# A change to a kernel

A Trainium2 kernel in raw Bass. Each change is traced through the code before it is run; then its result is given, and at the end why.

## The inputs

From the reference program:

~~~python
kernel_name = 'mk_flamingo_gated_d1_seqx_r4_92af99'
~~~

The reference program's inputs, by name, type and shape:

~~~text
x: float32 [4, 512, 512]
ctx_2048: float32 [4, 512, 512]
g_xattn: float32 [1]
g_ffn: float32 [1]
L0_xattn_Wq: float32 [512, 512]
L0_xattn_bq: float32 [512]
L0_xattn_Wk: float32 [512, 512]
L0_xattn_bk: float32 [512]
L0_xattn_Wv: float32 [512, 512]
L0_xattn_bv: float32 [512]
L0_xattn_Wo: float32 [512, 512]
L0_xattn_bo: float32 [512]
L0_ffn_weight: float32 [512, 512]
L0_ffn_scale_weight: float32 [512]
L0_ffn_bias: float32 [512]
~~~

## The kernel

This version passes the check below. Parts that the changes do not touch are left out, as marked.

~~~python
from contextlib import ExitStack
import concourse.bass as bass
from concourse import mybir
F32 = mybir.dt.float32
F32R = mybir.dt.float32r
ALU = mybir.AluOpType
ACT = mybir.ActivationFunctionType
AXIS_X = mybir.AxisListType.X
P = 128
B, S, D = 4, 512, 512
H, HD = 16, 32
KC = D // P
QH = P // HD
TILES = 2
TOK = TILES * P
CHUNKS = B * S // TOK
PER_B = S // TOK
OCT = 8
OCTS = P // OCT
PAIRS = OCT // 2
HT = H * TILES
BANK = 512
GROUPS = QH
GT = TOK // GROUPS
ROUNDS_A_BANK = BANK // (2 * GROUPS * H)
POOL_OCTS = 6
ACT_TOKENS = OCT // 2
EPS = 1e-5
HI, LO = 0, 1
DMA = 16
MOVES = GROUPS * QH
WARM = (12,)
def reached(engine, semaphore, value):
    if not (isinstance(value, int) and value <= 0):
        engine.wait_ge(semaphore, value)
def gated_attention_kernel(nc, x, ctx_t, g_attn, g_ffn, wq_t, bq, wk_t, bk, wv_t, bv, wo_t, bo,
                           wf_t, scale, bf, v_scratch, out):
    stack = ExitStack()
    with stack:
        def sb(name, shape, dt=F32):
            return stack.enter_context(nc.sbuf_tensor(name, shape, dt))
        def psum(name, banks=1):
            return stack.enter_context(nc.psum_tensor(name, [P, banks * BANK], F32))
        def sem(name):
            return stack.enter_context(nc.semaphore(name))
        weights = {n: sb(f"{n}_parts", [P, 2, KC, D], F32R) for n in ("wv", "wq", "wk", "wo", "wf")}
        ident = sb("ident", [P, P])
        same_token = sb("same_token", [P, OCT])
        bq_col, bk_col = sb("bq_col", [P, KC]), sb("bk_col", [P, KC])
        bv_row, bo_row, bf_row = sb("bv_row", [P, D]), sb("bo_row", [P, D]), sb("bf_row", [P, D])
        scale_row = sb("scale_row", [P, D])
        gates = sb("gates", [P, 2])
        tanh_g = sb("tanh_g", [P, 2])
        minus_half = sb("minus_half", [P, TILES])
# ... lines 55 to 59 left out
        rstd = [sb(f"rstd{i}", [P, TILES]) for i in (1, 2)]
        ctx_raw = sb("ctx_raw", [P, KC, TOK])
        ctx_parts = sb("ctx_parts", [P, 2, KC, TOK], F32R)
        xa_parts = sb("xa_parts", [P, 2, KC, TOK], F32R)
        x2_parts = sb("x2_parts", [P, 2, KC, TOK], F32R)
        q_t, k_t = sb("q_t", [P, GROUPS, KC, GT]), sb("k_t", [P, GROUPS, KC, GT])
        v_or_norm = sb("v_or_norm", [P, TILES, D])
        v_rows = x2_norm = v_or_norm
        q_pad = sb("q_pad", [P, GROUPS, QH, KC, GT])
        k_rows = sb("k_rows", [P, QH, KC, GT])
        k_keys = sb("k_keys", [P, GT, H])
        v_keys = sb("v_keys", [P, TILES * OCTS, HD])
        turned = sb("turned", [P, OCTS, 2, 2, H])
        peak = sb("peak", [P, OCTS, 2])
        probs = sb("probs", [P, OCTS, 2, H])
        total = sb("total", [P, OCTS, 2])
        inv_total = sb("inv_total", [P, OCTS, 2])
        probs_t = sb("probs_t", [P, OCTS, HT])
        spread = sb("spread", [P, OCTS, HT, OCT])
        late = sb("late", [P, 2, TOK * KC])
        x2_spare = sb("x2_spare", [P, TILES, D])
        wf_raw = sb("wf_raw", [P, KC, D // 2])
        attn_t = late[:, 0].rearrange("p (k n) -> p k n", k=KC)
        x2 = late[:, 1].rearrange("p (t n) -> p t n", t=TILES)
        spread_flat = spread[:].rearrange("p o h t -> p (o h t)").rearrange("p (s w) -> p s w", s=2)
        w_raw = [w.rearrange("p (k n) -> p k n", k=KC) for w in (
            spread_flat[:, 0], spread_flat[:, 1], late[:].rearrange("p a n -> p (a n)"))]
        acc = [psum(f"acc{i}") for i in range(2)]
        turn_ps = [psum(f"turn_ps{i}") for i in range(2)]
        score_ps = [psum(f"score_ps{i}") for i in range(2)]
        attn_ps = psum("attn_ps", 2)
        last_tile = ((acc[1], slice(0, D // 2)), (attn_ps, slice(D // 2, D)))
        biases_in, bv_in, consts_in = sem("biases_in"), sem("bv_in"), sem("consts_in")
        gates_in, scale_in = sem("gates_in"), sem("scale_in")
        x_in, res_in, ctx_in = sem("x_in"), sem("res_in"), sem("ctx_in")
        q_moved, k_moved, k_laid = sem("q_moved"), sem("k_moved"), sem("k_laid")
        q_saved = sem("q_saved")
        k_saved = sem("k_saved")
        v_saved, v_in = sem("v_saved"), sem("v_in")
        y_saved = [sem(f"y_saved{t}") for t in range(TILES)]
        y_spare_saved = sem("y_spare_saved")
        sp_passed, dve_passed = sem("sp_passed"), sem("dve_passed")
        zeroed, consts_made, gates_done, rows_scaled = (
            sem("zeroed"), sem("consts_made"), sem("gates_done"), sem("rows_scaled"))
        w_scaled, w_hi, w_lo = sem("w_scaled"), sem("w_hi"), sem("w_lo")
        v_mm, q_mm, k_mm, o_mm, f_mm = (sem(n) for n in ("v_mm", "q_mm", "k_mm", "o_mm", "f_mm"))
        score_mm, attn_mm, x1_turned, x2_turned = (
            sem(n) for n in ("score_mm", "attn_mm", "x1_turned", "x2_turned"))
        v_out, q_out, k_out, o_out, f_out, a_out = (
            sem(n) for n in ("v_out", "q_out", "k_out", "o_out", "f_out", "a_out"))
        x1_hi, x1_lo, x2_hi, x2_lo, ctx_hi, ctx_lo, at_hi, at_lo = (
            sem(n) for n in ("x1_hi", "x1_lo", "x2_hi", "x2_lo", "ctx_hi", "ctx_lo", "at_hi", "at_lo"))
        s_turned, s_peak, s_sub, s_exp, s_total, s_inv, s_probs, s_back = (
            sem(n) for n in ("s_turned", "s_peak", "s_sub", "s_exp", "s_total", "s_inv", "s_probs", "s_back"))
        spread_dve, spread_pool, spread_act = sem("spread_dve"), sem("spread_pool"), sem("spread_act")
# ... lines 115 to 119 left out
        n_done = [sem(f"n{i}_done") for i in (1, 2)]
        res_biased, x2_biased = sem("res_biased"), sem("x2_biased")
        q_scratch = nc.dram_tensor("q_scratch", (P, KC * TOK), F32, kind="Internal").ap()
        k_scratch = nc.dram_tensor("k_scratch", (P, KC * TOK), F32, kind="Internal").ap()
        x_rows = x.rearrange("b s d -> (b s) d")
        out_rows = out.rearrange("b s d -> (b s) d")
        def tiles_of(rows, c):
            return rows[bass.ds(c * TOK, TOK), :].rearrange("(t p) n -> p t n", p=P)
        def by_rows(w):
            return w.rearrange("(k p) n -> p k n", p=P)
        W_ORDER = [("wk", wk_t, 0, (0, P, D // 2)), ("wv", wv_t, 2, (0, D // 2)), ("wq", wq_t, 1, (0, D // 2)),
                   ("wo", wo_t, 0, (0, D // 2)), ("wf", wf_t, 3, (0, D // 2))]
        WK, WV, WQ, WO, WF = range(len(W_ORDER))
        def piece(w, n, j):
            starts = (*W_ORDER[n][3], D)
            return w[:, :, starts[j]:starts[j + 1]]
        def attn_rows(t, q):
            return attn_t[HD * q:HD * (q + 1), :, GT * t:GT * (t + 1)].rearrange("p m (o e) -> p m o e", e=OCT)
        def attn_block(t, q):
            return attn_ps[HD * t:HD * (t + 1), :].rearrange("p (o q m e) -> p q m o e", q=QH, m=KC, e=OCT)[:, q]
        def raw_piece(n, j):
            if n == WF:
                return (x2_spare[:].rearrange("p t (k n) -> p (t k) n", k=KC // TILES), wf_raw[:])[j]
            return piece(w_raw[W_ORDER[n][2]], n, j)
        def pieces_to(n, j):
            return sum(len(W_ORDER[m][3]) for m in range(n)) + j + 1
        w_in = {(n, j): sem(f"{w[0]}_in{j}") for n, w in enumerate(W_ORDER) for j in range(len(w[3]))}
        block = stack.enter_context(nc.Block())
        def steps(engine, step, ahead=2):
            step(0)
            step(1)
            with engine.Fori(2, CHUNKS - ahead) as i:
                step(i)
            for i in range(CHUNKS - ahead, CHUNKS + 1):
                step(i)
        def exists(c):
            return not isinstance(c, int) or 0 <= c < CHUNKS
        def first(c):
            return isinstance(c, int) and c == 0
        def final(c):
            return isinstance(c, int) and c == CHUNKS - 1
        def late_f(c):
            return isinstance(c, int) and c == CHUNKS - 3
        def at_parts(c):
            return x2_parts if first(c) else xa_parts
        def shared_spread(c):
            return first(c) or final(c)
        def x2_of(c):
            return x2_spare if isinstance(c, int) and c == CHUNKS - 2 else x2
        def f_banks(c, t):
            if final(c) and t == TILES - 1:
                return last_tile
            if isinstance(c, int) and c >= CHUNKS - 3:
                return ((score_ps[t], slice(0, D)),)
            return ((acc[t], slice(0, D)),)
        def groups_of(c, tile, engine):
            each = GROUPS // TILES
            if not final(c):
                return range(tile * each, (tile + 1) * each) if engine == "act" else ()
            return (tile * each + (0 if engine == "act" else 1),)
        @block.sync
        def _(sp):
            def load_x(c):
                reached(sp, x1_turned, TILES * c)
                sp.sem_inc(sp_passed, 1)
                sp.dma_start(x_norm[:], tiles_of(x_rows, c)).then_inc(x_in, DMA)
            def load_res(c):
                reached(sp, o_out, TILES * c)
                sp.sem_inc(sp_passed, 1)
                sp.dma_start(x_res[:], tiles_of(x_rows, c)).then_inc(res_in, DMA)
            def load_ctx(c):
                reached(sp, ctx_lo, c)
                sp.sem_inc(sp_passed, 1)
                sp.dma_start(ctx_raw[:], ctx_t[:, bass.ds(c * TOK, TOK)].rearrange(
                    "(k p) n -> p k n", p=P)).then_inc(ctx_in, DMA)
            def save_q(c):
                sp.wait_ge(q_out, KC * (c + 1))
                reached(sp, q_moved, DMA * GROUPS * c)
                sp.sem_inc(sp_passed, 1)
                sp.dma_start(q_scratch[:], q_t[:].rearrange("p t m n -> p (t m n)")).then_inc(q_saved, DMA)
            def load_q(c):
                sp.wait_ge(q_saved, DMA * (c + 1))
                sp.sem_inc(sp_passed, 1)
                reached(sp, score_mm, 2 * c)
                for t in range(GROUPS):
                    sp.dma_start(q_pad[HD * t:HD * (t + 1), t].rearrange("p q m n -> p q (m n)"),
                                 q_scratch[:].rearrange("(q d) (t x) -> t d q x", q=QH, t=GROUPS)[t]
                                 ).then_inc(q_moved, DMA)
            def save_k(c):
                sp.wait_ge(k_out, KC * (c + 1))
                reached(sp, k_moved, DMA * GROUPS * c)
                sp.sem_inc(sp_passed, 1)
                sp.dma_start(k_scratch[:], k_t[:].rearrange("p t m n -> p (t m n)")).then_inc(k_saved, DMA)
            def load_k(c):
                sp.wait_ge(k_saved, DMA * (c + 1))
                sp.sem_inc(sp_passed, 1)
                reached(sp, k_laid, c)
                for t in range(GROUPS):
                    sp.dma_start(k_rows[HD * t:HD * (t + 1)].rearrange("p q m n -> p q (m n)"),
                                 k_scratch[:].rearrange("(q d) (t x) -> t d q x", q=QH, t=GROUPS)[t]
                                 ).then_inc(k_moved, DMA)
            def save_v(c):
                sp.wait_ge(v_out, TILES * (c + 1))
                sp.sem_inc(sp_passed, 1)
                sp.dma_start(tiles_of(v_scratch, c), v_rows[:]).then_inc(v_saved, DMA)
            def load_v(c):
                sp.wait_ge(v_saved, DMA * (c + 1))
                reached(sp, attn_mm, 2 * c)
                sp.sem_inc(sp_passed, 1)
                sp.dma_start(v_keys[:], v_scratch[bass.ds(c * TOK, TOK), :].rearrange(
                    "(o t) (g d) -> (t g) o d", t=OCT, d=HD)).then_inc(v_in, DMA)
            def save_y(c, tiles=range(TILES)):
                for t in tiles:
                    for n, (_, cols) in enumerate(f_banks(c, t)):
                        sp.wait_ge(f_out, TILES * c + t + n + 1)
                        sp.sem_inc(sp_passed, 1)
                        sp.dma_start(out_rows[bass.ds(c * TOK + P * t, P), cols], x2_of(c)[:, t, cols]
                                     ).then_inc(y_saved[t] if x2_of(c) is x2 else y_spare_saved, DMA)
            def load_w(n, j):
                _, w, slot, _ = W_ORDER[n]
                for m in range(n):
                    if W_ORDER[m][2] == slot:
                        sp.wait_ge(w_lo, pieces_to(m, len(W_ORDER[m][3]) - 1))
                sp.dma_start(raw_piece(n, j), piece(by_rows(w), n, j)).then_inc(w_in[n, j], DMA)
# ... lines 244 to 282 left out
            def sync_step(i):
# ... lines 284 to 300 left out
                if exists(i - 1) and not late_f(i - 1):
                    save_y(i - 1)
                if exists(i + 1):
                    load_v(i + 1)
                if exists(i + 3):
                    load_x(i + 3)
            steps(sp, sync_step, ahead=3)
            sp.wait_ge(v_saved, DMA * CHUNKS)
            for t in range(TILES):
                sp.wait_ge(y_saved[t], DMA * (CHUNKS - 1 + (len(last_tile) - 1 if t == TILES - 1 else 0)))
            sp.wait_ge(y_spare_saved, DMA * TILES)
        @block.tensor
        def _(pe):
            def bank_free(user, c, b):
                if user in ("v", "o", "f"):
                    pe.wait_ge({"v": v_out, "o": o_out, "f": f_out}[user], TILES * c + b + 1)
                elif user:
                    pe.wait_ge({"q": q_out, "k": k_out}[user], KC * c + 2 * (b + 1))
            def product(dst, left, right, low_ready=None, right_low_ready=None, right_low_last=False):
                mixed = ((LO, HI), (HI, LO)) if right_low_last else ((HI, LO), (LO, HI))
# ... lines 321 to 327 left out
                return last
            def rows_layer(parts, w, done, high_ready, low_ready=None, banks=lambda t: ((acc[t], slice(0, D)),),
                           tiles=range(TILES), w_low_ready=None):
                for t in tiles:
                    high_ready(t)
                    for n, (bank, cols) in enumerate(banks(t)):
                        product(bank[:, cols], lambda a, k: parts[:, a, k, P * t:P * (t + 1)],
                                lambda b, k: weights[w][:, b, k, cols],
                                (lambda: low_ready(t)) if low_ready and n == 0 else None,
                                w_low_ready if t == 0 else None, bool(w_low_ready)).then_inc(done, 1)
            def cols_layer(w, parts, done, prev, prev_c, w_new=None, low_ready=None, blocks=range(2)):
                for b in blocks:
                    bank_free(prev, prev_c, b)
                    for m in (2 * b, 2 * b + 1):
# ... lines 342 to 345 left out
                            def w_low_ready(ready=ready):
                                pe.wait_ge(w_lo, ready)
                        last = product(acc[b][:, TOK * (m % 2):TOK * (m % 2 + 1)],
                                       lambda a, k: weights[w][:, a, k, P * m:P * (m + 1)],
                                       lambda c, k: parts[:, c, k, :],
                                       w_low_ready, low_ready if m == 0 else None)
                    last.then_inc(done, 1)
            def turn(src, done, t):
                for k in range(KC):
                    last = pe.transpose(turn_ps[t][:, P * k:P * (k + 1)], src[:, t, P * k:P * (k + 1)], ident[:])
                last.then_inc(done, 1)
            def turn_x1(c, prev):
                for t in range(TILES):
                    pe.wait_ge(n_done[0], TILES * c + t + 1)
                    prev(t)
                    turn(x_norm, x1_turned, t)
            def turn_x2(c, prev, tiles=range(TILES)):
                for t in tiles:
                    pe.wait_ge(n_done[1], TILES * c + t + 1)
                    prev(t)
                    turn(x2_norm, x2_turned, t)
            def x1_read(c):
                return lambda t: pe.wait_ge(x1_lo, TILES * c + t + 1)
            def x2_read(c):
                return lambda t: pe.wait_ge(x2_lo, TILES * c + t + 1)
            def v_layer(c, prev="q", t_done=None):
                def high_ready(t):
                    if t_done and t == 1:
                        t_done()
                    bank_free(prev, c, t)
                    if first(c) and t == 0:
                        pe.wait_ge(w_hi, pieces_to(WV, 1))
                rows_layer(ctx_parts, "wv", v_mm, high_ready,
                           w_low_ready=(lambda: pe.wait_ge(w_lo, pieces_to(WV, 1))) if first(c) else None)
            def q_layer(c, prev="k", prev_c=None, w_new=None, blocks=range(2)):
                if 0 in blocks:
                    pe.wait_ge(x1_lo, TILES * (c + 1))
                cols_layer("wq", xa_parts, q_mm, prev, c if prev_c is None else prev_c, w_new, blocks=blocks)
            def k_layer(c, prev, prev_c, blocks=range(2)):
                if first(c):
                    pe.wait_ge(ctx_hi, c + 1)
                    cols_layer("wk", ctx_parts, k_mm, prev, prev_c, WK, lambda: pe.wait_ge(ctx_lo, c + 1))
                else:
                    pe.wait_ge(ctx_lo, c + 1)
                    cols_layer("wk", ctx_parts, k_mm, prev, prev_c, blocks=blocks)
            def o_layer(c, prev, prev_c):
                def high_ready(t):
                    pe.wait_ge(at_hi, TILES * c + t + 1)
                    bank_free(prev, prev_c, t)
                rows_layer(at_parts(c), "wo", o_mm, high_ready, lambda t: pe.wait_ge(at_lo, TILES * c + t + 1))
            def f_layer(c, prev, prev_c):
                def high_ready(t):
                    pe.wait_ge(x2_hi, TILES * c + t + 1)
                    bank_free(prev, prev_c, t)
                rows_layer(x2_parts, "wf", f_mm, high_ready, lambda t: pe.wait_ge(x2_lo, TILES * c + t + 1))
            def late_f_tile(c, t, within=None):
                def high_ready(t):
                    pe.wait_ge(x2_hi, TILES * c + t + 1)
                    if late_f(c):
                        pe.wait_ge(s_turned, TILES * (CHUNKS - 1) + t + 1)
                    elif final(c) and t == TILES - 1:
                        pe.wait_ge(o_out, TILES * CHUNKS)
                        pe.wait_ge(at_hi, TILES * CHUNKS)
                    else:
                        pe.wait_ge(f_out, TILES * (c - 1) + t + 1)
                def low_ready(t):
                    if within:
                        within()
                    pe.wait_ge(x2_lo, TILES * c + t + 1)
                rows_layer(x2_parts, "wf", f_mm, high_ready, low_ready, lambda t: f_banks(c, t), (t,))
            def score(c):
                pe.wait_ge(q_moved, DMA * GROUPS * (c + 1))
                pe.wait_ge(k_laid, c + 1)
                for b in range(2):
                    reached(pe, s_turned, 2 * c if isinstance(c, int) and c == 0 else 2 * c - 1 + b)
                    for o in range(ROUNDS_A_BANK):
                        for pair in range(PAIRS):
                            n = PAIRS * (ROUNDS_A_BANK * b + o) + pair
                            last = pe.matmul(
                                score_ps[b][HD * pair:HD * (pair + 1), P * o:P * (o + 1)],
                                k_keys[:, 2 * n:2 * n + 2].rearrange("p s g -> p (s g)"),
                                q_pad[:].rearrange("p t q m (n s) -> p (t q m) n s", s=2)[:, :, n],
                                start=True, stop=True)
                    last.then_inc(score_mm, 1)
            def attend(c):
                pe.wait_ge(v_in, DMA * (c + 1))
                reached(pe, a_out, MOVES * c)
                for b, spread_done in enumerate((spread_dve, spread_pool)):
                    if shared_spread(c) and b == 0:
                        pe.wait_ge(spread_dve, c + 1)
                        pe.wait_ge(spread_act, 1 if first(c) else 2)
                    elif not shared_spread(c):
                        pe.wait_ge(spread_done, c + 1 if b == 0 else c)
                    for o in range(ROUNDS_A_BANK):
                        for t in range(GROUPS):
                            eight = ROUNDS_A_BANK * b + o
                            last = pe.matmul(
                                attn_ps[HD * t:HD * (t + 1), P * eight:P * (eight + 1)],
                                v_keys[:, GT // OCT * t + eight, :],
                                spread[:, GROUPS // TILES * eight + t // TILES, H * (t % TILES):H * (t % TILES + 1), :],
                                start=True, stop=True)
                    last.then_inc(attn_mm, 1)
            def keep_clock(count):
                for _ in range(count):
                    pe.matmul(score_ps[0][:, :P], ident[:], ident[:], start=True, stop=True)
            pe.wait_ge(consts_made, 1)
            keep_clock(WARM[0])
            k_layer(0, None, 0)
# ... lines 454 to 492 left out
            def last_tensor_step(i):
                late_f_tile(i - 2, 0, lambda: turn_x2(i - 2, x2_read(i - 3), (1,)))
                o_layer(i - 1, "o", i - 2)
                late_f_tile(i - 2, 1, lambda: turn_x2(i - 1, x2_read(i - 2), (0,)))
                late_f_tile(i - 1, 0, lambda: turn_x2(i - 1, x2_read(i - 2), (1,)))
                late_f_tile(i - 1, 1)
            steps(pe, tensor_step)
        @block.scalar
        def _(act):
            def high(dst, src):
                return nc.scalar.activation(dst, src, ACT.Identity)
            def turned_hi(parts, ready, done, c, free, tiles=range(TILES)):
                for t in tiles:
                    act.wait_ge(ready, TILES * c + t + 1)
                    free(t)
                    high(parts[:, HI, :, P * t:P * (t + 1)],
                         turn_ps[t][:].rearrange("p (k n) -> p k n", k=KC)).then_inc(done, 1)
            def x1_high(c):
                def free(t):
                    if exists(c - 2) and not first(c - 2):
                        act.wait_ge(o_mm, TILES * (c - 1))
                    else:
                        reached(act, q_mm, 2 * c)
                turned_hi(xa_parts, x1_turned, x1_hi, c, free)
            def x2_high(c, tiles=range(TILES)):
                def free(t):
                    reached(act, f_mm, TILES * (c - 1) + t + 1 if isinstance(c, int) and c > 0 else TILES * c)
                turned_hi(x2_parts, x2_turned, x2_hi, c, free, tiles)
            def ctx_high(c):
                act.wait_ge(ctx_in, DMA * (c + 1))
                reached(act, v_mm, 2 * c)
                high(ctx_parts[:, HI], ctx_raw[:]).then_inc(ctx_hi, 1)
            def exp(c):
                act.wait_ge(s_sub, c + 1)
                nc.scalar.activation(probs[:], probs[:], ACT.Exp).then_inc(s_exp, 1)
            def spread_some(c):
                act.wait_ge(s_back, c + 1)
                reached(act, attn_mm, 2 * c)
                if first(c):
                    act.wait_ge(w_lo, pieces_to(WO, 1))
                    act.wait_ge(consts_made, 2)
                for e in range(ACT_TOKENS):
                    last = nc.scalar.activation(spread[:, :, :, e], probs_t[:], ACT.Identity,
                                                scale=same_token[:, e:e + 1])
                last.then_inc(spread_act, 1)
            def cols_bias(c, dst, bias, ready, taken, each, done, blocks):
                if 0 in blocks:
# ... lines 540 to 547 left out
            def q_bias(c, blocks=range(2)):
                cols_bias(c, q_t, bq_col, q_mm, q_saved, DMA, q_out, blocks)
            def k_bias(c, blocks=range(2)):
                cols_bias(c, k_t, bk_col, k_mm, k_saved, DMA, k_out, blocks)
            def lay_keys(c):
                act.wait_ge(k_moved, DMA * GROUPS * (c + 1))
                reached(act, score_mm, 2 * c)
                nc.scalar.activation(k_keys[:].rearrange("p n (m q) -> p n m q", q=QH),
                                     k_rows[:].rearrange("p q m n -> p n m q"), ACT.Identity).then_inc(k_laid, 1)
# ... lines 557 to 565 left out
            def attn_high(c, tile):
                if tile == 0 and not first(c):
                    act.wait_ge(q_mm, 2 * (c + 2) if exists(c + 1) else 2 * CHUNKS)
                if final(c):
                    act.wait_ge(a_out, MOVES * c + QH * (tile + 1))
                    act.wait_ge(a_out_dve, QH * (tile + 1))
                else:
                    act.wait_ge(a_out, MOVES * c + MOVES // TILES * (tile + 1))
                high(at_parts(c)[:, HI, :, P * tile:P * (tile + 1)],
                     attn_t[:, :, P * tile:P * (tile + 1)]).then_inc(at_hi, 1)
            def w_high(n, j):
                name = W_ORDER[n][0]
                if n == WF:
                    act.wait_ge(w_scaled, j + 1)
                else:
                    act.wait_ge(w_in[n, j], DMA)
                high(piece(weights[name][:, HI], n, j), raw_piece(n, j)).then_inc(w_hi, 1)
# ... lines 583 to 646 left out
        def _(dve):
            def low(dst, src, hi):
                return nc.vector.tensor_tensor(dst, src, hi.bitcast(F32), ALU.subtract)
            def turned_lo(parts, hi_done, done, c, tiles=range(TILES)):
                for t in tiles:
                    dve.wait_ge(hi_done, TILES * c + t + 1)
                    n = slice(P * t, P * (t + 1))
                    low(parts[:, LO, :, n], turn_ps[t][:].rearrange("p (k n) -> p k n", k=KC),
                        parts[:, HI, :, n]).then_inc(done, 1)
            def row_stats(which, src, c, t):
                if which == 0 and t == 0:
                    dve.wait_ge(x_in, DMA * (c + 1))
                if which == 1:
                    dve.wait_ge(o_out, TILES * c + t + 1)
                nc.vector.bn_stats(stats[which][:, t, :], src[:, t, :]).then_inc(n_stats[which], 1)
            def variance(which, c, tiles):
# ... lines 663 to 669 left out
                nc.vector.tensor_scalar(var_eps[which][:, t], moments[which][:, t, 1], EPS, None,
                                        ALU.add).then_inc(n_eps[which], len(tiles))
            def norm_stats(which, src, c, tiles=(0, 1)):
                for t in tiles:
                    row_stats(which, src, c, t)
                variance(which, c, tiles)
            def norm_apply(which, src, dst, c, tiles=(0, 1)):
                dve.wait_ge(n_rstd[which], TILES * c + tiles[-1] + 1)
                for t in tiles:
                    nc.vector.tensor_scalar(dst[:, t, :], src[:, t, :], moments[which][:, t, 0:1],
                                            rstd[which][:, t:t + 1], ALU.subtract, ALU.mult
                                            ).then_inc(n_done[which], 1)
            def second_stats(c, t):
                norm_stats(1, x2_of(c), c, (t,))
            def second_apply(c, t):
                if t == 0:
                    dve.wait_ge(v_saved, DMA * (c + 2 if exists(c + 1) else CHUNKS))
                norm_apply(1, x2_of(c), x2_norm, c, (t,))
            def scale_w(j):
                dve.wait_ge(w_in[WF, j], DMA)
                raw = raw_piece(WF, j)
                nc.vector.tensor_tensor(raw, raw, scale_row[:, D // 2 * j:D // 2 * (j + 1)].unsqueeze(1)
                                        .broadcast_to([P, KC, D // 2]), ALU.mult).then_inc(w_scaled, 1)
            def w_low(n, j):
                name = W_ORDER[n][0]
                dve.wait_ge(w_hi, pieces_to(n, j))
                low(piece(weights[name][:, LO], n, j), raw_piece(n, j),
                    piece(weights[name][:, HI], n, j)).then_inc(w_lo, 1)
            def v_bias(c, t):
                dve.wait_ge(v_mm, TILES * c + t + 1)
                if exists(c - 2):
                    dve.wait_ge(x2_turned, TILES * (c - 1))
                else:
                    reached(dve, v_saved, DMA * c)
                nc.vector.tensor_tensor(v_rows[:, t, :], acc[t][:], bv_row[:], ALU.add).then_inc(v_out, 1)
            def scores_turn(c):
                flat = turned[:].rearrange("p o a b g -> p (o a b g)")
                for b in range(2):
                    dve.wait_ge(score_mm, 2 * c + b + 1)
                    nc.vector.transpose(
                        flat[:, BANK * b:BANK * (b + 1)].rearrange("p (e s x) -> p e s x", s=2, x=HT),
                        score_ps[b][:].rearrange("p (e x s) -> p e s x", x=HT, s=2)).then_inc(s_turned, 1)
            def own(token):
                return turned[:, :, token, token, :]
            def softmax_a(c):
                dve.wait_ge(s_turned, 2 * (c + 1))
                for s in range(2):
                    nc.vector.tensor_reduce(peak[:, :, s], own(s), AXIS_X, ALU.max).then_inc(s_peak, 1)
                for s in range(2):
                    dve.wait_ge(s_peak, 2 * c + s + 1)
                    last = nc.vector.tensor_tensor(probs[:, :, s, :], own(s),
                                                   peak[:, :, s].unsqueeze(2).broadcast_to([P, OCTS, H]),
                                                   ALU.subtract)
                last.then_inc(s_sub, 1)
            def softmax_b(c):
                dve.wait_ge(s_exp, c + 1)
                nc.vector.tensor_reduce(total[:], probs[:], AXIS_X, ALU.add).then_inc(s_total, 1)
                dve.wait_ge(s_total, c + 1)
                nc.vector.reciprocal(inv_total[:], total[:]).then_inc(s_inv, 1)
                dve.wait_ge(s_inv, c + 1)
                nc.vector.tensor_tensor(probs[:], probs[:], inv_total[:].unsqueeze(3).broadcast_to([P, OCTS, 2, H]),
                                        ALU.mult).then_inc(s_probs, 1)
                dve.wait_ge(s_probs, c + 1)
                nc.vector.transpose(probs_t[:].rearrange("p o c -> p (o c)"),
                                    probs[:].rearrange("p o s g -> p (o s g)")).then_inc(s_back, 1)
            def spread_first(c):
                dve.wait_ge(s_back, c + 1)
                reached(dve, attn_mm, 2 * c)
                if shared_spread(c):
                    nc.vector.tensor_tensor(
                        spread[:, :, :, ACT_TOKENS:].rearrange("p o h t -> p (o h) t"),
                        probs_t[:].rearrange("p o h -> p (o h)").unsqueeze(2).broadcast_to(
                            [P, OCTS * HT, OCT - ACT_TOKENS]),
                        same_token[:, ACT_TOKENS:].unsqueeze(1).broadcast_to([P, OCTS * HT, OCT - ACT_TOKENS]),
                        ALU.mult).then_inc(spread_dve, 1)
                    return
                n = OCTS - POOL_OCTS
                nc.vector.tensor_tensor(
                    spread[:, :n].rearrange("p o h t -> p (o h) t"),
                    probs_t[:, :n].rearrange("p o h -> p (o h)").unsqueeze(2).broadcast_to([P, n * HT, OCT]),
                    same_token[:].unsqueeze(1).broadcast_to([P, n * HT, OCT]), ALU.mult).then_inc(spread_dve, 1)
            def attn_low(c, t):
                dve.wait_ge(at_hi, TILES * c + t + 1)
                n = slice(P * t, P * (t + 1))
                low(at_parts(c)[:, LO, :, n], attn_t[:, :, n], at_parts(c)[:, HI, :, n]).then_inc(at_lo, 1)
            def attn_some(c, tile):
                if tile == 0:
                    dve.wait_ge(attn_mm, 2 * (c + 1))
                    dve.wait_ge(at_lo, TILES * c)
                for t in groups_of(c, tile, "dve"):
                    for q in range(QH):
                        nc.vector.tensor_copy(attn_rows(t, q), attn_block(t, q)).then_inc(a_out_dve, 1)
            def f_residual(c, t):
                dve.wait_ge(x2_biased, TILES * c + t + 1)
                for n, (bank, cols) in enumerate(f_banks(c, t)):
                    dve.wait_ge(f_mm, TILES * c + t + n + 1)
                    nc.vector.scalar_tensor_tensor(x2_of(c)[:, t, cols], bank[:, cols], tanh_g[:, 1:2],
                                                   x2_of(c)[:, t, cols], ALU.mult, ALU.add).then_inc(f_out, 1)
            def o_residual(c, t):
                if x2_of(c) is x2:
                    reached(dve, y_saved[t], DMA * (c - 1 if final(c) else c))
                dve.wait_ge(o_mm, TILES * c + t + 1)
                dve.wait_ge(res_biased, TILES * c + t + 1)
                nc.vector.scalar_tensor_tensor(x2_of(c)[:, t, :], acc[t][:], tanh_g[:, 0:1], x_res[:, t, :],
                                               ALU.mult, ALU.add).then_inc(o_out, 1)
            dve.wait_ge(ctx_hi, 1)
            low(ctx_parts[:, LO], ctx_raw[:], ctx_parts[:, HI]).then_inc(ctx_lo, 1)
# ... lines 777 to 804 left out
            def second_step():
# ... lines 806 to 812 left out
                for row, n in ((bo_row, 0), (bf_row, 1)):
                    nc.vector.tensor_scalar(row[:], row[:], tanh_g[:, n:n + 1], None, ALU.mult).then_inc(rows_scaled, 1)
                dve.wait_ge(scale_in, DMA)
                scale_w(0)
# ... lines 817 to 897 left out
        def _(pool):
            def root(which, c, first=0, count=TILES):
                t = slice(first, first + count)
                pool.wait_ge(n_eps[which], TILES * c + first + count)
                nc.gpsimd.tensor_tensor(rstd[which][:, t], var_eps[which][:, t], minus_half[:, t],
                                        ALU.pow).then_inc(n_rstd[which], count)
            def ctx_low(c):
                pool.wait_ge(ctx_hi, c + 1)
                nc.gpsimd.tensor_tensor(ctx_parts[:, LO], ctx_raw[:], ctx_parts[:, HI].bitcast(F32),
                                        ALU.subtract).then_inc(ctx_lo, 1)
            def res_bias(c):
                pool.wait_ge(res_in, DMA * (c + 1))
                for t in range(TILES):
                    nc.gpsimd.tensor_tensor(x_res[:, t, :], x_res[:, t, :], bo_row[:], ALU.add
                                            ).then_inc(res_biased, 1)
            def x2_bias(c):
                for t in range(TILES):
                    pool.wait_ge(n_done[1], TILES * c + t + 1)
                    nc.gpsimd.tensor_tensor(x2_of(c)[:, t, :], x2_of(c)[:, t, :], bf_row[:], ALU.add
                                            ).then_inc(x2_biased, 1)
            def spread_last(c):
                pool.wait_ge(s_back, c + 1)
                reached(pool, attn_mm, 2 * c)
                first = OCTS - POOL_OCTS
                nc.gpsimd.tensor_tensor(
                    spread[:, first:].rearrange("p o h t -> p (o h) t"),
                    probs_t[:, first:].rearrange("p o h -> p (o h)").unsqueeze(2).broadcast_to(
                        [P, POOL_OCTS * HT, OCT]),
                    same_token[:].unsqueeze(1).broadcast_to([P, POOL_OCTS * HT, OCT]),
                    ALU.mult).then_inc(spread_pool, 1)
            made = sem("made")
            nc.gpsimd.memset(ident[:], 0.0).then_inc(made, 1)
            nc.gpsimd.memset(same_token[:], 1.0).then_inc(made, 1)
            nc.gpsimd.memset(minus_half[:], -0.5).then_inc(made, 1)
            pool.wait_ge(made, 3)
            nc.gpsimd.affine_select(out=ident[:], in_=ident[:], compare_op=ALU.not_equal, fill=1.0, base=0,
                                    pattern=[[-1, P]], channel_multiplier=1).then_inc(consts_made, 1)
            nc.gpsimd.affine_select(out=same_token[:], in_=same_token[:], compare_op=ALU.is_ge, fill=0.0, base=0,
                                    pattern=[[-H, OCT]], channel_multiplier=1).then_inc(made, 1)
            pool.wait_ge(made, 4)
            nc.gpsimd.affine_select(out=same_token[:], in_=same_token[:], compare_op=ALU.is_ge, fill=0.0,
                                    base=H - 1, pattern=[[H, OCT]], channel_multiplier=-1).then_inc(consts_made, 1)
            nc.gpsimd.memset(q_pad[:], 0.0).then_inc(zeroed, 1)
            root(0, 0)
            ctx_low(1)
            root(0, 1)
            def pool_step(i):
                if exists(i) and not shared_spread(i):
                    spread_last(i)
                if exists(i - 1):
# ... lines 948 to 953 left out
                if exists(i):
                    if first(i):
                        ctx_low(2)
                        pool.wait_ge(rows_scaled, 2)
                    res_bias(i)
                if exists(i + 2) and not first(i):
                    ctx_low(i + 2)
            steps(pool, pool_step)
def kernel(**inputs):
# ... lines 963 to 967 left out
    def cols(v):
        return v.reshape(KC, P).T
# ... lines 970 to 982 left out
    args = [nc.dram_tensor(k, v.shape, _mybir.dt.from_np(v.dtype), kind="ExternalInput").ap()
            for k, v in arrays.items()]
    args.append(nc.dram_tensor("v_scratch", (B * S, D), _mybir.dt.float32, kind="Internal").ap())
    args.append(nc.dram_tensor("out", (B, S, D), _mybir.dt.float32, kind="ExternalOutput").ap())
# ... lines 987 to 990 left out
~~~

## The check

Each version is built for the chip and then run in the instruction-level simulator with its race detector on. The run must end, and the outputs must be finite and agree with the reference within bounds. A version can fail by a data race, a semaphore race, a deadlock, NaN or inf, wrong values, a read of memory that it has not written, or a refusal by the build. The simulator fills memory that was never written with NaN and refuses most reads of bytes that still belong to an earlier tile.

## Change 1, to the kernel above

~~~diff
--- before.py
+++ after.py
@@ -22,13 +22,17 @@
 BANK = 512
 GROUPS = QH
 GT = TOK // GROUPS
-ROUNDS_A_BANK = BANK // (2 * GROUPS * H)
+ROWS = P // 2
+ROW_TOK = OCT // 2
+EIGHTS = GT // OCT
+PAD = ROWS // HD
+ACT_TOKENS = ROW_TOK // 2
 POOL_OCTS = 6
-ACT_TOKENS = OCT // 2
 EPS = 1e-5
 HI, LO = 0, 1
 DMA = 16
 MOVES = GROUPS * QH
+V_SAVED = 4 * DMA
 WARM = (12,)
 def reached(engine, semaphore, value):
     if not (isinstance(value, int) and value <= 0):
@@ -45,7 +49,8 @@
             return stack.enter_context(nc.semaphore(name))
         weights = {n: sb(f"{n}_parts", [P, 2, KC, D], F32R) for n in ("wv", "wq", "wk", "wo", "wf")}
         ident = sb("ident", [P, P])
-        same_token = sb("same_token", [P, OCT])
+        same_token = sb("same_token", [P, ROW_TOK])
+        one_of_oct = sb("one_of_oct", [P, OCT])
         bq_col, bk_col = sb("bq_col", [P, KC]), sb("bk_col", [P, KC])
         bv_row, bo_row, bf_row = sb("bv_row", [P, D]), sb("bo_row", [P, D]), sb("bf_row", [P, D])
         scale_row = sb("scale_row", [P, D])
@@ -65,7 +70,7 @@
         q_t, k_t = sb("q_t", [P, GROUPS, KC, GT]), sb("k_t", [P, GROUPS, KC, GT])
         v_or_norm = sb("v_or_norm", [P, TILES, D])
         v_rows = x2_norm = v_or_norm
-        q_pad = sb("q_pad", [P, GROUPS, QH, KC, GT])
+        q_pad = sb("q_pad", [P, PAD, QH, KC, GT])
         k_rows = sb("k_rows", [P, QH, KC, GT])
         k_keys = sb("k_keys", [P, GT, H])
         v_keys = sb("v_keys", [P, TILES * OCTS, HD])
@@ -75,15 +80,16 @@
         total = sb("total", [P, OCTS, 2])
         inv_total = sb("inv_total", [P, OCTS, 2])
         probs_t = sb("probs_t", [P, OCTS, HT])
-        spread = sb("spread", [P, OCTS, HT, OCT])
+        spread = sb("spread", [P, OCTS, HT, ROW_TOK])
+        raw_spare = sb("raw_spare", [P, KC * D])
         late = sb("late", [P, 2, TOK * KC])
         x2_spare = sb("x2_spare", [P, TILES, D])
         wf_raw = sb("wf_raw", [P, KC, D // 2])
         attn_t = late[:, 0].rearrange("p (k n) -> p k n", k=KC)
         x2 = late[:, 1].rearrange("p (t n) -> p t n", t=TILES)
-        spread_flat = spread[:].rearrange("p o h t -> p (o h t)").rearrange("p (s w) -> p s w", s=2)
+        spread_flat = spread[:].rearrange("p o h t -> p (o h t)")
         w_raw = [w.rearrange("p (k n) -> p k n", k=KC) for w in (
-            spread_flat[:, 0], spread_flat[:, 1], late[:].rearrange("p a n -> p (a n)"))]
+            spread_flat, raw_spare[:], late[:].rearrange("p a n -> p (a n)"))]
         acc = [psum(f"acc{i}") for i in range(2)]
         turn_ps = [psum(f"turn_ps{i}") for i in range(2)]
         score_ps = [psum(f"score_ps{i}") for i in range(2)]
@@ -98,7 +104,7 @@
         v_saved, v_in = sem("v_saved"), sem("v_in")
         y_saved = [sem(f"y_saved{t}") for t in range(TILES)]
         y_spare_saved = sem("y_spare_saved")
-        sp_passed, dve_passed = sem("sp_passed"), sem("dve_passed")
+        sp_passed, dve_passed, pe_passed = sem("sp_passed"), sem("dve_passed"), sem("pe_passed")
         zeroed, consts_made, gates_done, rows_scaled = (
             sem("zeroed"), sem("consts_made"), sem("gates_done"), sem("rows_scaled"))
         w_scaled, w_hi, w_lo = sem("w_scaled"), sem("w_hi"), sem("w_lo")
@@ -125,6 +131,8 @@
         out_rows = out.rearrange("b s d -> (b s) d")
         def tiles_of(rows, c):
             return rows[bass.ds(c * TOK, TOK), :].rearrange("(t p) n -> p t n", p=P)
+        def v_halves(c):
+            return v_scratch[bass.ds(c * TOK, TOK), :].rearrange("(r n) d -> r n d", r=2)
         def by_rows(w):
             return w.rearrange("(k p) n -> p k n", p=P)
         W_ORDER = [("wk", wk_t, 0, (0, P, D // 2)), ("wv", wv_t, 2, (0, D // 2)), ("wq", wq_t, 1, (0, D // 2)),
@@ -134,9 +142,11 @@
             starts = (*W_ORDER[n][3], D)
             return w[:, :, starts[j]:starts[j + 1]]
         def attn_rows(t, q):
-            return attn_t[HD * q:HD * (q + 1), :, GT * t:GT * (t + 1)].rearrange("p m (o e) -> p m o e", e=OCT)
+            return attn_t[HD * q:HD * (q + 1), :, GT * t:GT * (t + 1)].rearrange(
+                "p m (o e) -> p m o e", e=ROW_TOK)
         def attn_block(t, q):
-            return attn_ps[HD * t:HD * (t + 1), :].rearrange("p (o q m e) -> p q m o e", q=QH, m=KC, e=OCT)[:, q]
+            return attn_ps[HD * t:HD * (t + 1), :].rearrange(
+                "p (o q m e) -> p q m o e", q=QH, m=KC, e=ROW_TOK)[:, q]
         def raw_piece(n, j):
             if n == WF:
                 return (x2_spare[:].rearrange("p t (k n) -> p (t k) n", k=KC // TILES), wf_raw[:])[j]
@@ -202,7 +212,7 @@
                 sp.sem_inc(sp_passed, 1)
                 reached(sp, score_mm, 2 * c)
                 for t in range(GROUPS):
-                    sp.dma_start(q_pad[HD * t:HD * (t + 1), t].rearrange("p q m n -> p q (m n)"),
+                    sp.dma_start(q_pad[HD * t:HD * (t + 1), t % PAD].rearrange("p q m n -> p q (m n)"),
                                  q_scratch[:].rearrange("(q d) (t x) -> t d q x", q=QH, t=GROUPS)[t]
                                  ).then_inc(q_moved, DMA)
             def save_k(c):
@@ -221,13 +231,18 @@
             def save_v(c):
                 sp.wait_ge(v_out, TILES * (c + 1))
                 sp.sem_inc(sp_passed, 1)
-                sp.dma_start(tiles_of(v_scratch, c), v_rows[:]).then_inc(v_saved, DMA)
+                for half in range(2):
+                    for r in range(2):
+                        part = 2 * half + r
+                        sp.dma_start(v_halves(c)[r].rearrange("(t h n) d -> h n t d", t=TILES, h=2)[half],
+                                     v_rows[HD * part:HD * (part + 1)]).then_inc(v_saved, DMA)
             def load_v(c):
-                sp.wait_ge(v_saved, DMA * (c + 1))
+                sp.wait_ge(v_saved, V_SAVED * (c + 1))
                 reached(sp, attn_mm, 2 * c)
                 sp.sem_inc(sp_passed, 1)
-                sp.dma_start(v_keys[:], v_scratch[bass.ds(c * TOK, TOK), :].rearrange(
-                    "(o t) (g d) -> (t g) o d", t=OCT, d=HD)).then_inc(v_in, DMA)
+                for r in range(2):
+                    sp.dma_start(v_keys[ROWS * r:ROWS * (r + 1)], v_halves(c)[r].rearrange(
+                        "(o e) (g d) -> (e g) o d", e=ROW_TOK, d=HD)).then_inc(v_in, DMA)
             def save_y(c, tiles=range(TILES)):
                 for t in tiles:
                     for n, (_, cols) in enumerate(f_banks(c, t)):
@@ -305,7 +320,7 @@
                 if exists(i + 3):
                     load_x(i + 3)
             steps(sp, sync_step, ahead=3)
-            sp.wait_ge(v_saved, DMA * CHUNKS)
+            sp.wait_ge(v_saved, V_SAVED * CHUNKS)
             for t in range(TILES):
                 sp.wait_ge(y_saved[t], DMA * (CHUNKS - 1 + (len(last_tile) - 1 if t == TILES - 1 else 0)))
             sp.wait_ge(y_spare_saved, DMA * TILES)
@@ -416,19 +431,22 @@
             def score(c):
                 pe.wait_ge(q_moved, DMA * GROUPS * (c + 1))
                 pe.wait_ge(k_laid, c + 1)
-                for b in range(2):
-                    reached(pe, s_turned, 2 * c if isinstance(c, int) and c == 0 else 2 * c - 1 + b)
-                    for o in range(ROUNDS_A_BANK):
-                        for pair in range(PAIRS):
-                            n = PAIRS * (ROUNDS_A_BANK * b + o) + pair
+                reached(pe, s_turned, 2 * c)
+                pe.sem_inc(pe_passed, 1)
+                for o in range(EIGHTS):
+                    for pair in range(PAIRS):
+                        n = GT // 2 * (pair // 2) + ROW_TOK * o + 2 * (pair % 2)
+                        for r in range(2):
+                            half = slice(ROWS * r, ROWS * (r + 1))
                             last = pe.matmul(
-                                score_ps[b][HD * pair:HD * (pair + 1), P * o:P * (o + 1)],
-                                k_keys[:, 2 * n:2 * n + 2].rearrange("p s g -> p (s g)"),
-                                q_pad[:].rearrange("p t q m (n s) -> p (t q m) n s", s=2)[:, :, n],
+                                score_ps[r][HD * pair:HD * (pair + 1), ROWS * o:ROWS * (o + 1)],
+                                k_keys[half, n:n + 2].rearrange("p s g -> p (s g)"),
+                                q_pad[half, :, :, :, n:n + 2].rearrange("p t q m s -> p (t q m) s"),
                                 start=True, stop=True)
-                    last.then_inc(score_mm, 1)
+                            if o == EIGHTS - 1 and pair == PAIRS - 1:
+                                last.then_inc(score_mm, 1)
             def attend(c):
-                pe.wait_ge(v_in, DMA * (c + 1))
+                pe.wait_ge(v_in, 2 * DMA * (c + 1))
                 reached(pe, a_out, MOVES * c)
                 for b, spread_done in enumerate((spread_dve, spread_pool)):
                     if shared_spread(c) and b == 0:
@@ -436,14 +454,17 @@
                         pe.wait_ge(spread_act, 1 if first(c) else 2)
                     elif not shared_spread(c):
                         pe.wait_ge(spread_done, c + 1 if b == 0 else c)
-                    for o in range(ROUNDS_A_BANK):
+                    pe.sem_inc(pe_passed, 1)
+                    for eight in range(EIGHTS // 2 * b, EIGHTS // 2 * (b + 1)):
                         for t in range(GROUPS):
-                            eight = ROUNDS_A_BANK * b + o
-                            last = pe.matmul(
-                                attn_ps[HD * t:HD * (t + 1), P * eight:P * (eight + 1)],
-                                v_keys[:, GT // OCT * t + eight, :],
-                                spread[:, GROUPS // TILES * eight + t // TILES, H * (t % TILES):H * (t % TILES + 1), :],
-                                start=True, stop=True)
+                            for r in range(2):
+                                half = slice(ROWS * r, ROWS * (r + 1))
+                                last = pe.matmul(
+                                    attn_ps[HD * t:HD * (t + 1), BANK * r + ROWS * eight:BANK * r + ROWS * (eight + 1)],
+                                    v_keys[half, EIGHTS * t + eight, :],
+                                    spread[half, GROUPS // TILES * eight + t // TILES,
+                                           H * (t % TILES):H * (t % TILES + 1), :],
+                                    start=True, stop=True)
                     last.then_inc(attn_mm, 1)
             def keep_clock(count):
                 for _ in range(count):
@@ -683,7 +704,7 @@
                 norm_stats(1, x2_of(c), c, (t,))
             def second_apply(c, t):
                 if t == 0:
-                    dve.wait_ge(v_saved, DMA * (c + 2 if exists(c + 1) else CHUNKS))
+                    dve.wait_ge(v_saved, V_SAVED * (c + 2 if exists(c + 1) else CHUNKS))
                 norm_apply(1, x2_of(c), x2_norm, c, (t,))
             def scale_w(j):
                 dve.wait_ge(w_in[WF, j], DMA)
@@ -700,14 +721,14 @@
                 if exists(c - 2):
                     dve.wait_ge(x2_turned, TILES * (c - 1))
                 else:
-                    reached(dve, v_saved, DMA * c)
+                    reached(dve, v_saved, V_SAVED * c)
                 nc.vector.tensor_tensor(v_rows[:, t, :], acc[t][:], bv_row[:], ALU.add).then_inc(v_out, 1)
             def scores_turn(c):
-                flat = turned[:].rearrange("p o a b g -> p (o a b g)")
+                by_half = turned[:].rearrange("p (o r) a b g -> p r o (a b g)", r=2)
                 for b in range(2):
                     dve.wait_ge(score_mm, 2 * c + b + 1)
                     nc.vector.transpose(
-                        flat[:, BANK * b:BANK * (b + 1)].rearrange("p (e s x) -> p e s x", s=2, x=HT),
+                        by_half[:, b].rearrange("p e (s x) -> p e s x", s=2),
                         score_ps[b][:].rearrange("p (e x s) -> p e s x", x=HT, s=2)).then_inc(s_turned, 1)
             def own(token):
                 return turned[:, :, token, token, :]
@@ -739,15 +760,15 @@
                     nc.vector.tensor_tensor(
                         spread[:, :, :, ACT_TOKENS:].rearrange("p o h t -> p (o h) t"),
                         probs_t[:].rearrange("p o h -> p (o h)").unsqueeze(2).broadcast_to(
-                            [P, OCTS * HT, OCT - ACT_TOKENS]),
-                        same_token[:, ACT_TOKENS:].unsqueeze(1).broadcast_to([P, OCTS * HT, OCT - ACT_TOKENS]),
+                            [P, OCTS * HT, ROW_TOK - ACT_TOKENS]),
+                        same_token[:, ACT_TOKENS:].unsqueeze(1).broadcast_to([P, OCTS * HT, ROW_TOK - ACT_TOKENS]),
                         ALU.mult).then_inc(spread_dve, 1)
                     return
                 n = OCTS - POOL_OCTS
                 nc.vector.tensor_tensor(
                     spread[:, :n].rearrange("p o h t -> p (o h) t"),
-                    probs_t[:, :n].rearrange("p o h -> p (o h)").unsqueeze(2).broadcast_to([P, n * HT, OCT]),
-                    same_token[:].unsqueeze(1).broadcast_to([P, n * HT, OCT]), ALU.mult).then_inc(spread_dve, 1)
+                    probs_t[:, :n].rearrange("p o h -> p (o h)").unsqueeze(2).broadcast_to([P, n * HT, ROW_TOK]),
+                    same_token[:].unsqueeze(1).broadcast_to([P, n * HT, ROW_TOK]), ALU.mult).then_inc(spread_dve, 1)
             def attn_low(c, t):
                 dve.wait_ge(at_hi, TILES * c + t + 1)
                 n = slice(P * t, P * (t + 1))
@@ -922,21 +943,24 @@
                 nc.gpsimd.tensor_tensor(
                     spread[:, first:].rearrange("p o h t -> p (o h) t"),
                     probs_t[:, first:].rearrange("p o h -> p (o h)").unsqueeze(2).broadcast_to(
-                        [P, POOL_OCTS * HT, OCT]),
-                    same_token[:].unsqueeze(1).broadcast_to([P, POOL_OCTS * HT, OCT]),
+                        [P, POOL_OCTS * HT, ROW_TOK]),
+                    same_token[:].unsqueeze(1).broadcast_to([P, POOL_OCTS * HT, ROW_TOK]),
                     ALU.mult).then_inc(spread_pool, 1)
             made = sem("made")
             nc.gpsimd.memset(ident[:], 0.0).then_inc(made, 1)
-            nc.gpsimd.memset(same_token[:], 1.0).then_inc(made, 1)
+            nc.gpsimd.memset(one_of_oct[:], 1.0).then_inc(made, 1)
             nc.gpsimd.memset(minus_half[:], -0.5).then_inc(made, 1)
             pool.wait_ge(made, 3)
             nc.gpsimd.affine_select(out=ident[:], in_=ident[:], compare_op=ALU.not_equal, fill=1.0, base=0,
                                     pattern=[[-1, P]], channel_multiplier=1).then_inc(consts_made, 1)
-            nc.gpsimd.affine_select(out=same_token[:], in_=same_token[:], compare_op=ALU.is_ge, fill=0.0, base=0,
+            nc.gpsimd.affine_select(out=one_of_oct[:], in_=one_of_oct[:], compare_op=ALU.is_ge, fill=0.0, base=0,
                                     pattern=[[-H, OCT]], channel_multiplier=1).then_inc(made, 1)
             pool.wait_ge(made, 4)
-            nc.gpsimd.affine_select(out=same_token[:], in_=same_token[:], compare_op=ALU.is_ge, fill=0.0,
-                                    base=H - 1, pattern=[[H, OCT]], channel_multiplier=-1).then_inc(consts_made, 1)
+            nc.gpsimd.affine_select(out=one_of_oct[:], in_=one_of_oct[:], compare_op=ALU.is_ge, fill=0.0,
+                                    base=H - 1, pattern=[[H, OCT]], channel_multiplier=-1).then_inc(made, 1)
+            pool.wait_ge(made, 5)
+            nc.gpsimd.tensor_tensor(same_token[:], one_of_oct[:, :ROW_TOK], one_of_oct[:, ROW_TOK:], ALU.add
+                                    ).then_inc(consts_made, 1)
             nc.gpsimd.memset(q_pad[:], 0.0).then_inc(zeroed, 1)
             root(0, 0)
             ctx_low(1)
~~~

### Trace

1. The diff in order.
 - Constants: ROWS=64, ROW_TOK=4, EIGHTS=8, PAD=2, ACT_TOKENS 4→2, V_SAVED=64; `ROUNDS_A_BANK` goes.
 - SBUF: `same_token` [P,4], new `one_of_oct` [P,8], `q_pad` with 2 pads, `spread` with 4 tokens, new `raw_spare`.
 - `w_raw` slots, new semaphore `pe_passed`, new view `v_halves`, `attn_rows`/`attn_block` with e=4.
 - SP: `load_q` index t % PAD, `save_v` as four DMAs, `load_v` as two, final `v_saved` wait.
 - PE: `score` and `attend` split into row halves; `score_mm` increments move.
 - DVE: `v_saved` waits, `scores_turn`, `spread_first`. Pool: `spread_last`, the construction of `same_token`.

2. Space. `q_pad` falls from 16 KiB to 8 KiB a partition. `spread` is 16*32*4 = 2048 fp32 (8 KiB, from 16), and `raw_spare` adds 8 KiB. The total shrinks.

3. Raw weights. Slot 0 is now all of `spread` (2048 = KC*D), slot 1 is `raw_spare`, and slot 2 is `late`. Slot 0 holds wk, then wo. `load_w` for wo waits for wk's last `w_lo`. `spread_some(0)` waits `w_lo, pieces_to(WO, 1)` before it writes `spread`. Slot 1 holds wq only, which a DMA writes under `w_in` before `w_high` reads it. No byte is read under a new name unwritten.

4. `same_token`. `one_of_oct[p,e]` is 1 where p//16 == e. Columns 0..3 plus columns 4..7 give 1 where (p//16)%4 == e. `made` goes to 3 by memsets, 4, then 5; the in-place select waits for 4 and the add waits for 5. `consts_made` still reaches 1 at `ident` and 2 at the add. The wait between Pool instructions is present each time, and both inputs are SBUF.

5. `q_pad`. Groups 0..3 go to partitions 32t and pad t%2: (0,0), (32,1), (64,0), (96,1). Half 0 therefore holds groups 0 and 1 in separate pads, half 1 groups 2 and 3. The other blocks keep the zeros of `memset(q_pad[:])`. The loads write the same positions every chunk, so the zeros stay. The wait on `zeroed` is in lines not shown.

6. `score` operands. For o=0: pair 0 n=0, pair 1 n=2, pair 2 n=32, pair 3 n=34. For o=7, pair 3: n=32+28+2=62, and n:n+2 ends at 64 = GT. Stationary: 64 rows by 2*16=32 columns. Moving: strides 1024, 256, 64 for t, q, m merge; 32*2=64 columns. Output: `score_ps[r]`, partitions 32*pair, columns 64*o, last 448..511. This fits one bank. Start partitions 0/64 and 32*pair agree with the 32-aligned tile positions.

7. Can row tiles collide in a bank? The PSUM page of the Trainium skill says that two different row tiles must not write one bank × quadrant at once. Here r=0 writes only `score_ps[0]` and r=1 only `score_ps[1]`; in `attend`, the output starts at 512*r, so r=0 has bank 0 and r=1 bank 1. The pairs that can overlap have separate banks.

8. Score increments. At o=7, pair=3, r=0 gives 2c+1 and r=1 gives 2c+2. `scores_turn` b=0 waits 2c+1 and reads bank r=0, all of whose matmuls were issued earlier. The TensorE page of the Trainium skill states that matmuls complete in program order. The still-running r=1 matmul writes the other bank. `load_q` and `lay_keys` wait for 2c, so both halves of the former chunk.

9. Does the stricter `reached(pe, s_turned, 2 * c)` make a cycle? Chunk 0 skips it; chunk 1 waits for 2, chunk 7 for 14. The old code waited for the same 2c before b=1, still in the same call. The DVE transposes of c-1 need only `score_mm` up to 2c, already incremented by PE. There is no cycle. It also protects both banks, since both are now written from the start.

10. Turned layout. Source columns are (e x s) with e=o, x=(t%2,q,m), s the query token. The destination `by_half[:, b]` takes octs 2*o+r, each 64 elements as (s x), x being key (token, head) after the 32x32 transpose. The old index was 2*eight + t//2, and r = t//2, so this is equal. `own(token)` still picks the diagonal. Sizes are 8*2*32 = 512 on both sides, and b=0 and b=1 together fill all 16 octs before `softmax_a` waits `s_turned` 2(c+1).

11. Token mapping. Partition 32*pair + 16*s + g equals 64*h + 16*e + g with h=pair//2, e=2*(pair%2)+s. The group's token is 32h+4o+e. After the second transpose `probs_t` has this partition, oct 2*eight+t//2 and column 16*(t%2)+4q+m. The mask (p//16)%4 == e puts each probability in its own token column. Act writes e=0,1 and DVE e=2,3 in the shared form; otherwise DVE has octs 0..9 and Pool 10..15.

12. Does V follow the same token order? `save_v` part 2*half+r takes partitions 32*part: token 128*tile+64*half+32r+n, that is group 2*tile+half. It lands at row 128r+64*tile+32*half+n = 128r+32*group+n. `load_v` puts row 128r+4o+e at partition 64r+16e+g, slot o. `attend` reads slot 8t+eight, hence group t, token 32r+4*eight+e. This matches step 11. Shapes: [32,2,512] to [32,2,512], and [64,32,32] to the same; e and g merge at stride 32.

13. `attend` output. Column 512r+64*eight+4*h+e, as (o q m e), gives o=8r+eight and token 4o+e = 32r+4*eight+e. `attn_rows` uses token 4o+e. `attn_block` spans 16*4*4*4 = 1024 columns. For b=0 the octs read are 0..7, for b=1 8..15; DVE's ten cover the first half and Pool's wait precedes the second.

14. Both banks are now written while b=0. Is a reader of bank 1 still active? `attn_block` always spans both banks, and PE waits `a_out, MOVES * c` before b=0. `attn_some` waits for `attn_mm` 2(c+1), the last matmul of both halves. `attn_copy` is partly left out, but its block needs both halves. The last F tile waits for final `at_hi`, which waits for `a_out` and `a_out_dve`, before it uses `attn_ps`.

15. DMA counts. `v_saved`: 4*16 = 64 a chunk; waits are 64(c+1), 64c, 64(c+2) or 64*8, and finally 512. Chunk 0 reaches 64, chunk 7 512. Each requires the full count, so four parallel transfers cannot satisfy it early. Can the next save be in flight during the wait in `second_apply(c)` for 64(c+2)? Save c+2 needs `v_bias(c+2)`, which waits `x2_turned` 2(c+1) and so follows that apply. `v_in`: 32 a chunk against `2 * DMA * (c + 1)`. The next load waits `attn_mm` 2(c+1), reached only after `attend(c)` passed its wait.

16. `pe_passed` is incremented twice a chunk and printed code never waits for it. Whether a left-out line still waits on `v_saved` in the old unit cannot be read here; every printed one was changed.

17. Weighing. The riskiest access is the 64-row matmul pair with concurrent row tiles; `score_ps[r]` and `BANK * r` separate the banks. The riskiest index chain, V through scratch, closes in step 12. No printed line fails, so the forecast is a pass, with some doubt left for unseen step functions.

Verdict before the run: it passes the check (chance of passing: 86 in 100).

### Result

The version passed the check. It also gave the right result on a Trainium2 chip.

## Why change 1 passed

A near version failed with a semaphore race:

~~~text
SemaphoreRace: PE (I-818) waits for semaphore $114 v_in >= 16, which can be met by SP (I-110) (incremented it to 16) and also by SP (I-111) (incremented it to 32): on hardware the wait may pass after either.
~~~

From that version to this one:

~~~diff
--- before.py
+++ after.py
@@ -447,5 +447,5 @@
                                 last.then_inc(score_mm, 1)
             def attend(c):
-                pe.wait_ge(v_in, DMA * (c + 1))
+                pe.wait_ge(v_in, 2 * DMA * (c + 1))
                 reached(pe, a_out, MOVES * c)
                 for b, spread_done in enumerate((spread_dve, spread_pool)):
~~~

`load_v` used to fill `v_keys` with one transfer. It now issues two under `for r in range(2)`, each writing 64 partitions and each adding 16 to `v_in`. `attend` reads both halves through `v_keys[half, EIGHTS * t + eight, :]`, so chunk c is complete only at 32(c+1).

The line that keeps this right is `pe.wait_ge(v_in, 2 * DMA * (c + 1))`: 32 for chunk 0 and 256 for chunk 7. The next `load_v` first waits for `attn_mm` 2(c+1), so no later transfer can supply the missing counts.

The near version kept `DMA * (c + 1)`. Its message says that `v_in >= 16` can be met by I-110 and also by I-111, likely the two halves for chunk 0. The DMA page of the Trainium skill explains the harm. Two transfers in flight mix their engine counts, and an intermediate value does not say which bytes have landed. From chunk 1 the short wait, 32, is already met by chunk 0's transfers, so stale or partial V could be read (not run).

The row split holds because r=0 and r=1 write different banks: `score_ps[r]`, and `BANK * r` in `attn_ps`.

The trace in hindsight. The forecast was right. Step 15 decided it: `v_in` gains 32 a chunk against `2 * DMA * (c + 1)`, with the next load held by `attn_mm`. That is the line on which the near version differs. Steps 7 and 12 close the bank and V-order risks.

Step 16 is false in "incremented twice a chunk". `score` does it once, and `attend` does it inside the loop over b, so it is three times a chunk. No printed line waits for `pe_passed`. Step 14 is inexact in calling `attn_copy` "partly left out": no printed line of the kernel or the diff shows that name.

Steps 5, 14 and 16 left doubts in unprinted lines: the `zeroed` wait, the reads in `attn_copy`, and any other `v_saved` wait. The pass settles these for the checker. The correct chip run is separate evidence of right output.

To carry over. When one DMA is split into several in flight on the same semaphore, recount every wait on it to the full total per round, and check that the next round cannot start before the consumer has passed its wait or the issuing engine has itself waited for this round's full total.
